# A change to a kernel

A Trainium2 kernel in raw Bass. Each change is traced through the code before it is run; then its result is given, and at the end why.

## The inputs

From the reference program:

~~~python
kernel_name = 'mk_vit_tower_d1_tok_img1024_r4_b16b6e'
~~~

The reference program's inputs, by name, type and shape:

~~~text
x: float32 [32, 3, 224, 224]
L0_tok_W: float32 [256, 588]
L0_tok_b: float32 [256]
L0_attn_wq: float32 [256, 256]
L0_attn_wk: float32 [256, 64]
L0_attn_wv: float32 [256, 64]
L0_attn_wo: float32 [256, 256]
L0_ffn_clip_x: float32 [1]
L0_ffn_clip_down: float32 [1]
L0_ffn_w_gate: float32 [704, 256]
L0_ffn_w_up: float32 [704, 256]
L0_ffn_w_down: float32 [256, 704]
~~~

## The kernel

This version passes the check below. Parts that the changes do not touch are left out, as marked.

~~~python
from contextlib import ExitStack
import numpy as np
import concourse.bass as bass
from concourse import mybir
F32 = mybir.dt.float32
BF16 = mybir.dt.bfloat16
FP16 = mybir.dt.float16
INT8 = mybir.dt.int8
ALU = mybir.AluOpType
ACT = mybir.ActivationFunctionType
AX = mybir.AxisListType
P = 128
IMAGES, CHANNELS, PATCH, GRID = 32, 3, 14, 16
TOKENS = GRID * GRID
TB = TOKENS // P
D = 256
DC = D // P
K_PATCH = CHANNELS * PATCH * PATCH
KC = -(-(K_PATCH + 1) // P)
K_LAST = K_PATCH + 1 - (KC - 1) * P
HEADS, KV, HD = 16, 4, 16
GROUPS = HEADS // KV
QK = HEADS + KV
QKV_COLS = (HEADS + 2 * KV) * HD
I = 704
IM = -(-I // P)
IH = I - (IM - 1) * P
EPS = 1e-5
# ... lines 29 to 32 left out
W_UNIT = 64.0
# ... lines 34 to 38 left out
GT = 512
# ... lines 40 to 45 left out
class Image:
    def __init__(self, pair, offset):
        self.pair, self.offset = pair, offset
        self.known = isinstance(pair, int)
        self.n = 2 * pair + offset
        self.parity = offset % 2
        self.half = pair + offset // 2
    def __add__(self, k):
        return Image(self.pair, self.offset + k)
    def exists(self):
        return not self.known or 0 <= self.n < IMAGES
FIRST_LOOPED, LOOPED_PAIRS = 4, (IMAGES - 8) // 2
LEAD_IN = [Image(0, n) for n in range(-2, FIRST_LOOPED)]
LEAD_OUT = [Image(0, n) for n in range(FIRST_LOOPED + 2 * LOOPED_PAIRS, IMAGES + 1)]
def over_images(eng, step):
    for x in LEAD_IN:
        step(x)
    with eng.Fori(0, LOOPED_PAIRS) as i:
        step(Image(i, FIRST_LOOPED))
        step(Image(i, FIRST_LOOPED + 1))
    for x in LEAD_OUT:
        step(x)
def wait(eng, sem, value):
# ... lines 69 to 78 stand in the diff
            return ctx.enter_context(nc.semaphore(name))
        def sb(name, shape, dt):
            return ctx.enter_context(nc.sbuf_tensor(name, shape, dt))
        act_all = sb("act_all", [P, NG * A_COLS], F32)
        wg_t = sb("wg_t", [P, DC, I], BF16)[:, :, :]
        wu_t = sb("wu_t", [P, DC, I], BF16)[:, :, :]
        wd_t = sb("wd_t", [P, IM, D], BF16)
        w_scale = sb("w_scale", [P, 2 * IM + DC], F32)
        down_row = sb("down_row", [P, D], F32)
# ... lines 88 to 97 left out
        def part(cols, dt=F32, rows=P):
            words = cols if dt == F32 else cols // 2
            view = act_all[0:rows, at[0]:at[0] + words]
            at[0] += words
            assert at[0] <= H_AT
            return view if dt == F32 else view.bitcast(dt)
        xt = [part(KC * TOKENS).rearrange("p (c t) -> p c t", c=KC) for _ in range(2)]
        x_parts = [part(2 * KC * TOKENS, FP16).rearrange("p (s c t) -> p s c t", s=2, c=KC) for _ in range(2)]
        we = part(2 * KC * D, FP16).rearrange("p (s c e) -> p s c e", s=2, c=KC)
        wqkv = part(2 * DC * QKV_COLS, FP16).rearrange("p (s c e) -> p s c e", s=2, c=DC)
        wo = part(2 * DC * D, FP16).rearrange("p (s c e) -> p s c e", s=2, c=DC)
        raw = act_all[:, NG * A_COLS - KC * D - DC * QKV_COLS - DC * D:NG * A_COLS]
# ... lines 110 to 117 stand in the diff
        qk = part(TB * QK * HD).rearrange("p (b h d) -> p b h d", b=TB, h=QK)
        qk_of_qkv = qkv[:, :, 0:QK * HD].rearrange("p b (h d) -> p b h d", h=QK)
        rope_s = part(2 * TB * HD).rearrange("p (s b h d) -> p s b h d", s=2, b=TB, h=1)
        stack = part(TB * QK * 64, FP16).rearrange("p (b h k) -> p b h k", b=TB, h=QK)
        max_stack = part(TB * QK * 32, FP16).rearrange("p (b h k) -> p b h k", b=TB, h=QK)
        max_op = part(5 * TOKENS, FP16).rearrange("p (g t) -> p g t", g=5)
        q_op = [part(8 * TOKENS, FP16).rearrange("p (g t) -> p g t", g=8) for _ in range(2)]
        k_op = [part(2 * TOKENS, FP16).rearrange("p (g t) -> p g t", g=2) for _ in range(2)]
# ... lines 126 to 128 left out
        o_sb = part(GROUPS * TOKENS).rearrange("p (g t) -> p g t", g=GROUPS)
        on = part(TB * D).rearrange("p (b e) -> p b e", b=TB)
        on_t = part(2 * DC * TOKENS, FP16).rearrange("p (s c t) -> p s c t", s=2, c=DC)
        h1 = [part(TB * D).rearrange("p (b e) -> p b e", b=TB) for _ in range(2)]
        eye_f = part(P)
# ... lines 134 to 139 left out
        mv = part(TB * 2).rearrange("p (b s) -> p b s", b=TB)
        var = part(TB)
        rstd = part(TB)
# ... lines 143 to 156 left out
        ones = part(P)
# ... lines 158 to 168 left out
        pair = [ctx.enter_context(nc.psum_tensor(f"pair{k}", [P, 1024], F32)) for k in range(4)]
        bank = [pair[k // 2][:, 512 * (k % 2):512 * (k % 2 + 1)] for k in range(8)]
        shared = bank[0:2]
        st_bank = bank[2:4]
        max_bank = bank[4:6]
        o_bank = bank[6:8]
# ... lines 175 to 178 left out
        consts_ready = sem("consts_ready")
        prep = sem("prep")
        weights_quantised = sem("weights_quantised")
        weights_turned = sem("weights_turned")
        weights_ready = sem("weights_ready")
        xt_loaded = [sem("xt_loaded0"), sem("xt_loaded1")]
        weights_high = sem("weights_high")
# ... lines 186 to 199 stand in the diff
        qk_ready = sem("qk_ready")
        high_ready = sem("high_ready")
        low_ready = sem("low_ready")
        stack_copied = sem("stack_copied")
# ... lines 204 to 248 left out
        def fence(eng):
            eng.sem_inc(waits_passed, 1)
        def h_of(img, tb=None):
            if tb is None:
                return h_all[:, bass.ds(img.n * (TB * D), TB * D)]
            return h_all[:, bass.ds(img.n * (TB * D) + tb * D, D)]
        block = ctx.enter_context(nc.Block())
        @block.sync
        def _(sp):
            def load_x(par, n):
                sp.dma_start(xt[par], x_t[n]).then_inc(xt_loaded[par], 16)
            sp.dma_start(raw_we, w_emb).then_inc(emb_loaded, 16)
            load_x(0, 0)
            sp.dma_start(eye_f, eye).then_inc(consts_loaded, 16)
            sp.dma_start(tri_f, tri).then_inc(consts_loaded, 16)
            sp.dma_start(small[:, 0:2], clips).then_inc(consts_loaded, 16)
            sp.dma_start(raw_wqkv, w_qkv).then_inc(consts_loaded, 16)
            sp.dma_start(rope_s.rearrange("p s b h d -> p s b (h d)"), rope).then_inc(consts_loaded, 16)
            load_x(1, 1)
            sp.dma_start(raw_wo, w_o).then_inc(consts_loaded, 16)
            for natural, w in ((gate_n, w_gate), (up_n, w_up)):
                full = (IM - 1) * P
                sp.dma_start(natural[:, 0:IM - 1, :],
                             w[0:full, :].rearrange("(m p) e -> p m e", p=P)).then_inc(ffn_loaded, 16)
                for half in range(2):
                    sp.dma_start(natural[IH * half:IH * (half + 1), IM - 1, :],
                                 w[full:I, :]).then_inc(ffn_loaded, 16)
            def store_h1(n, k):
                sp.wait_ge(read["out"], n + 1)
# ... lines 278 to 295 stand in the diff
                if g == 0:
                    sp.wait_ge(xq_first_ready, 1)
                else:
                    sp.wait_ge(xq_ready, g)
                if g >= 2:
                    sp.wait_ge(up_done, (g - 1) * IM)
                sp.dma_start_transpose(xq_t[k].rearrange("p b c t -> p (b c) t"),
# ... lines 303 to 305 left out
            for k in range(2):
                sp.wait_ge(xq_turned[k], 8 * NG)
            sp.wait_ge(act_ready, len(DVE_M) * NG)
            sp.wait_ge(act_by_pool, len(POOL_M) * NG)
            def load_g(g, slot):
                sp.dma_start(h_in[slot], out_grp[:, g]).then_inc(g_loaded[slot], 16)
            def store_g(turn, slot, load=True):
                g = 4 * turn + slot
                sp.wait_ge(y_ready, g + 1)
                sp.dma_start(out_grp[:, g], h_in[slot]).then_inc(y_stored[slot], 16)
                if load:
                    other = (slot + 2) % 4
                    sp.wait_ge(y_stored[other], 16 * (turn if slot < 2 else turn + 1))
# ... lines 319 to 328 left out
            for slot in range(4):
                sp.wait_ge(y_stored[slot], 16 * (NG // 4))
        @block.tensor
        def _(pe):
            def take_bank(x, job):
                at = JOBS.index(job)
                back = 2
                while True:
                    turn, place = divmod(at - back, len(JOBS))
                    kind, nth = JOBS[place]
                    img = x + (ROLE[kind] + turn)
                    if img.exists():
                        wait(pe, read[kind], img.n * PER_IMAGE[kind] + (nth + 1))
                        break
                    back += 2
                    if turn < -3:
                        break
# ... lines 346 to 352 stand in the diff
                    pe.wait_ge(x_high_ready, z.n + 1)
                    pe.wait_ge(x_low_ready, z.n + 1)
                xs = x_parts[z.parity]
# ... lines 356 to 385 stand in the diff
            def max_turn(x, tb):
                y = x + 1
                b = take_bank(x, ("max_t", tb))
                if tb == 0:
                    pe.wait_ge(high_ready, y.n * 2 + 2)
                    pe.wait_ge(low_ready, y.n + 1)
                for g in range(5):
                    mm = pe.transpose(b[:, g * 64:(g + 1) * 64].bitcast(FP16),
                                      max_stack[:, tb, 4 * g:4 * g + 4, :].rearrange("p h k -> p (h k)"), eye_h)
                mm.then_inc(done["max_t"], 1)
            def stack_turn(x, y, part_):
                if part_ == 0:
                    b = take_bank(x, ("stack_t", 0))
# ... lines 399 to 405 left out
                for k, p in enumerate(pairs):
                    for tb in range(TB):
                        o = (k * TB + tb) * 64
                        mm = pe.transpose(b[:, o:o + 64].bitcast(FP16),
                                          stack[:, tb, 2 * p:2 * p + 2, :].rearrange("p h k -> p (h k)"), eye_h)
                mm.then_inc(done["stack_t"], 1)
            def unit_pair(x, p):
                y = x + 1
                qt, kt = UNIT_TILES[p // 2]
                if p == 0:
                    pe.wait_ge(read["max_t"], y.n * 2 + 1)
                    wait(pe, read["stack_t"], y.n * 3)
                if p == 2:
                    pe.wait_ge(read["max_t"], y.n * 2 + 2)
                wait(pe, unit_reduced, y.n * PAIRS_U + p)
# ... lines 421 to 425 left out
                for g in range(GROUPS):
                    for j in range(2):
                        kv = 2 * (p % 2) + j
                        rows = slice(32 * kv, 32 * kv + 32)
                        mm = pe.matmul(max_bank[j][:, g * P:(g + 1) * P], max_op[rows, g, qt * P:(qt + 1) * P],
                                       max_op[rows, 4, kt * P:(kt + 1) * P],
                                       start=(qt != kt), stop=True, skip_group_check=True)
                mm.then_inc(unit_scored, 1)
            def score_pair(x, i):
                if i == 0:
                    pe.wait_ge(read["stack_t"], x.n * 3 + 2)
# ... lines 437 to 443 left out
                for rows, b in zip(halves, st_bank):
                    mm = pe.matmul(b[:, TOKENS:3 * P], k[rows, kp, P:TOKENS], q[rows, i, P:TOKENS],
                                   start=True, stop=True)
                mm.then_inc(scored, 1)
            def attend(x, g):
# ... lines 449 to 460 left out
                for kv in range(KV):
                    mm = pe.matmul(b[32 * kv:32 * kv + 32, cols + P:cols + TOKENS], v[:, 1, kv, :],
# ... lines 463 to 465 left out
            def o_turn(x, tb):
# ... lines 467 to 470 left out
                for g in range(GROUPS):
                    mm = pe.transpose(b[:, g * P:(g + 1) * P], o_sb[:, g, tb * P:(tb + 1) * P], eye_f)
                mm.then_inc(done["o_t"], 1)
            def on_turn(x):
                w = x + -1
                b = take_bank(x, ("on_t", 0))
                pe.wait_ge(read["o_t"], w.n * 2 + 2)
                for c in range(DC):
                    for tb in range(TB):
                        mm = pe.transpose(b[:, (c * TB + tb) * P:(c * TB + tb + 1) * P],
                                          on[:, tb, c * P:(c + 1) * P], eye_f)
                mm.then_inc(done["on_t"], 1)
            def out_project(x):
                w = x + -1
                b = take_bank(x, ("out", 0))
                pe.wait_ge(read["on_t"], w.n + 1)
                for tb in range(TB):
                    for c in range(DC):
                        for sx, sw in PARTS:
                            mm = pe.matmul(b[:, tb * D:(tb + 1) * D], on_t[:, sx, c, tb * P:(tb + 1) * P],
                                           wo[:, sw, c, :], start=(c == 0 and (sx, sw) == PARTS[0]),
                                           stop=(c == DC - 1 and (sx, sw) == PARTS[-1]))
                mm.then_inc(done["out"], 1)
            def turn_weights(k):
                if k == 0:
                    pe.wait_ge(exp_done, IMAGES * PAIRS_S)
                    pe.wait_ge(read["stack_t"], IMAGES * 3)
                    pe.wait_ge(o_copied, IMAGES * 2)
                    pe.wait_ge(weights_quantised, 1)
                if k < 2:
                    for c in range(DC):
                        for m in range(IM):
                            rows = P if m < IM - 1 else IH
                            mm = pe.transpose(bank[2 + 2 * k + c][:, m * 64:m * 64 + rows // 2].bitcast(BF16),
                                              (gate_q, up_q)[k][0:rows, m, c * P:(c + 1) * P],
                                              eye_b[0:rows, 0:rows])
                else:
                    for m in range(IM):
                        for c in range(DC):
                            at_ = ((m % 4) * DC + c) * 64
                            b = bank[6 + m // 4]
# ... lines 512 to 514 left out
                            else:
                                for half in range(2):
                                    pe.transpose(b[IH * half:IH * half + IH, at_:at_ + 64].bitcast(BF16),
                                                 down_q[:, c, m * P:I], eye_b[:, :])
                    for c in range(DC):
# ... lines 520 to 525 stand in the diff
                if z:
                    patch(x, 0)
                if w:
                    attend(x + -1, 3)
                if X:
                    stack_turn(x, x, 1)
                if z:
                    patch(x, 1)
# ... lines 534 to 544 left out
                    unit_pair(x, 0)
                if X:
                    score_pair(x, 2)
                if w:
# ... lines 549 to 556 stand in the diff
                    score_pair(x, 3)
                if y:
                    unit_pair(x, 1)
                if X:
# ... lines 561 to 598 left out
            def gate_up(half, k):
                g = 2 * half + k
                pe.wait_ge(xq_turned[k], 16 * half + 16)
                xs = xq_t[k]
                for m in range(IM):
                    slot = m % 3
                    for b, w, signal in ((bank[2 + slot], wg_t, gate_done), (bank[5 + slot], wu_t, up_done)):
                        if signal is gate_done:
                            wait(pe, silu_ready, g * IM + (m - 2))
                        elif m in POOL_M:
                            wait(pe, up_copied, g * len(POOL_M) + POOL_M.index(m))
                        else:
                            wait(pe, act_ready, g * len(DVE_M) + (DVE_M.index(m) - 1))
                        if m < IM - 1:
                            for c in range(DC):
                                mm = pe.matmul(b[:, :], w[:, c, m * P:(m + 1) * P], xs[:, :, c, :],
                                               start=(c == 0), stop=(c == DC - 1))
                        else:
                            for half_ in range(2):
                                for c in range(DC):
                                    mm = pe.matmul(b[IH * half_:IH * (half_ + 1), 0:GT // 2], w[:, c, m * P:I],
                                                   xs[:, half_ * (GTT // 2):(half_ + 1) * (GTT // 2), c, :],
                                                   start=(c == 0), stop=(c == DC - 1))
                        mm.then_inc(signal, 1)
# ... lines 623 to 633 left out
            def down(g, k):
                if not isinstance(g, int) or g >= 2:
                    pe.wait_ge(down_scaled, g - 1)
                for m in range(IM):
                    if m % 3 == 0:
                        pe.wait_ge(aq_ready, g * 2 + (m // 3 + 1))
                    for t in range(GTT):
# ... lines 641 to 644 left out
                        else:
                            rows, o = slice(IH * (t // 2), IH * (t // 2) + IH), m * GT + (t % 2) * P
                            lhs, rhs = aq[k][rows, o:o + P], wd_t[rows, m, :]
                        mm = pe.matmul(b, lhs, rhs, start=(m == 0 and t % 2 == 0), stop=(m == IM - 1),
                                       skip_group_check=True)
                mm.then_inc(down_done, 1)
            down(0, 0)
            down(1, 1)
            with pe.Fori(1, NG // 2) as i:
                down(2 * i, 0)
# ... lines 655 to 686 stand in the diff
                wait(act, pv_done, y.n * 4 - 4)
                act.activation(v_aug[y.parity][:, :, :, 0:HD],
                               qkv[:, :, QK * HD:QKV_COLS].rearrange("p b (h d) -> p b h d", h=KV),
                               ACT.Copy).then_inc(v_ready, 1)
            def high(x):
                z = x + 2
                act.wait_ge(qk_ready, z.n + 1)
                wait(act, done["max_t"], z.n * 2)
                wait(act, stack_copied, z.n * 2)
                wait(act, stack_high, z.n)
                act.activation(max_stack[:, :, :, 0:16], qk[:, :, :, :], ACT.Copy).then_inc(high_ready, 1)
                act.activation(max_stack[:, :, HEADS:QK, 16:32], qk[:, :, HEADS:QK, :],
                               ACT.Copy).then_inc(high_ready, 1)
            def high_again(x):
                y = x + 1
                act.wait_ge(high_ready, y.n * 2 + 1)
                wait(act, done["stack_t"], y.n * 3)
                act.activation(stack[:, :, 0:HEADS, 32:48], max_stack[:, :, 0:HEADS, 0:16],
                               ACT.Copy).then_inc(stack_high, 1)
            def max_turned(x):
                y = x + 1
                act.wait_ge(done["max_t"], y.n * 2 + 2)
                act.wait_ge(read["max_t"], y.n * 2 + 1)
                act.activation(max_op[:, :, P:TOKENS],
                               shared[JOBS.index(("max_t", 1)) % 2][:, 0:320].bitcast(FP16).rearrange(
                                   "p (g t) -> p g t", g=5), ACT.Copy).then_inc(read["max_t"], 1)
            def stacked(y, k):
                act.wait_ge(done["stack_t"], y.n * 3 + (k + 1))
                if k == 0:
                    wait(act, scored, y.n * PAIRS_S - PAIRS_S)
                    act.activation(k_op[y.parity].rearrange("p g t -> p (g t)"),
                                   shared[JOBS.index(("stack_t", 0)) % 2][:, 0:256].bitcast(FP16),
                                   ACT.Copy).then_inc(read["stack_t"], 1)
                else:
                    act.activation(q_op[y.parity][:, 4 * (k - 1):4 * k, :].rearrange("p g t -> p (g t)"),
                                   max_bank[k - 1][:, :].bitcast(FP16), ACT.Copy).then_inc(read["stack_t"], 1)
            def exp_pair(x, i):
                act.wait_ge(scored, x.n * PAIRS_S + (i + 1))
                if i % 2 == 0:
                    wait(act, pv_done, x.n * 4 + (i // 2 - 1))
                o = 2 * i % 8
                act.activation(probs[:, o:o + 2, 0:3, :].rearrange("p h k s -> p h (k s)"),
                               pair[1][:, :].rearrange("p (h c) -> p h c", h=2)[:, :, 0:3 * P],
                               ACT.Exp, scale=SCALE).then_inc(exp_done, 1)
            def o_copy(img, b):
                act.wait_ge(pv_done, img.n * 4 + (2 * b + 2))
                if b == 0:
                    wait(act, done["o_t"], img.n * 2)
                act.activation(o_sb[:, 2 * b:2 * b + 2, :].rearrange("p g t -> p (g t)"), o_bank[b][:, :],
                               ACT.Copy).then_inc(o_copied, 1)
            def on_turned(x):
                w = x + -1
                act.wait_ge(done["on_t"], w.n + 1)
                wait(act, done["out"], w.n)
                act.activation(on_t[:, 0].rearrange("p c t -> p (c t)"), shared[JOBS.index(("on_t", 0)) % 2][:, :],
                               ACT.Copy).then_inc(on_high_ready, 1)
            act.wait_ge(emb_loaded, 16)
            act.activation(we[:, 0], raw_we, ACT.Copy, scale=W_UNIT).then_inc(weights_high, 1)
# ... lines 745 to 750 stand in the diff
            act.wait_ge(consts_ready, 1)
            def step(x):
                v, z, y, w = (x + 3).exists(), (x + 2).exists(), (x + 1).exists(), (x + -1).exists()
# ... lines 754 to 765 stand in the diff
                    exp_pair(x, 1)
                if y:
                    max_turned(x)
                    values(x)
                if X:
                    exp_pair(x, 2)
                if y:
# ... lines 773 to 780 stand in the diff
                    stacked(x + 1, 0)
                if X:
                    exp_pair(x, 4)
                if z:
# ... lines 785 to 803 left out
            def widen_first():
                act.wait_ge(x_first_quantised, 1)
                act.activation(xq[0].rearrange("p t e -> p (t e)"), x8[0], ACT.Copy).then_inc(xq_first_ready, 1)
            def copy_up(g, m):
                j = POOL_M.index(m)
                act.wait_ge(up_done, g * IM + (m + 1))
                wait(act, act_by_pool, g * len(POOL_M) + (j - 1))
                act.activation(up_sb[j], bank[5 + m % 3][:, :], ACT.Copy, scale=gate_scale[:, IM + m:IM + m + 1]
                               ).then_inc(up_copied, 1)
            def pass_b(half, k):
                g = 2 * half + k
                for m in range(IM):
                    cols = GT if m < IM - 1 else GT // 2
                    act.wait_ge(gate_done, g * IM + (m + 1))
                    if m in POOL_M:
                        wait(act, act_by_pool, g * len(POOL_M) + POOL_M.index(m))
                    else:
                        wait(act, act_ready, g * len(DVE_M) + (DVE_M.index(m) - 1))
                    act.activation(silu[m % 3][:, 0:cols], bank[2 + m % 3][:, 0:cols], ACT.Silu,
                                   scale=gate_scale[:, m:m + 1]).then_inc(silu_ready, 1)
# ... lines 824 to 832 left out
            def widen(g, k):
                for half, (lo, hi) in enumerate(A_HALVES):
                    if isinstance(g, int) and g == 0:
                        act.wait_ge(a_quantised, 2)
                    else:
                        act.wait_ge(a_quantised, g * 2 + (half + 1))
                    if half == 0 and (not isinstance(g, int) or g >= 2):
                        act.wait_ge(down_done, g - 1)
                    act.activation(aq[k][:, lo:hi], q8[k][:, lo:hi], ACT.Copy).then_inc(aq_ready, 1)
# ... lines 842 to 847 left out
        def _(pool):
# ... lines 849 to 854 left out
            def rotate(x):
                z = x + 2
                pool.wait_ge(read["qkv"], z.n * 2 + 2)
                wait(pool, qk_ready, z.n)
                pool.tensor_tensor(rot_a, qk_of_qkv, rope_s[:, 0].to_broadcast([P, TB, QK, HD]),
                                   ALU.mult).then_inc(rot_a_ready, 1)
            def rotate_cross(x):
                z = x + 2
                pool.wait_ge(read["qkv"], z.n * 2 + 2)
                wait(pool, qk_ready, z.n)
                for half in range(2):
                    to = slice(8 * half, 8 * half + 8)
                    of = slice(8 - 8 * half, 16 - 8 * half)
                    op = pool.tensor_tensor(rot_b[:, :, :, to], qk_of_qkv[:, :, :, of],
                                            rope_s[:, 1, :, :, to].to_broadcast([P, TB, QK, 8]), ALU.mult)
# ... lines 870 to 872 left out
            def add_rotated(x):
                z = x + 2
                wait(pool, high_ready, z.n * 2)
                wait(pool, low_ready, z.n)
                wait(pool, stack_copied, z.n * 2)
                pool.wait_ge(rot_b_ready, z.n + 1)
                pool.wait_ge(rot_a_ready, z.n + 1)
                pool.tensor_tensor(flat(qk), flat(rot_a), flat(rot_b), ALU.add).then_inc(qk_ready, 1)
            def x_low(v):
# ... lines 882 to 896 stand in the diff
                    mask(x, 2)
                    mask(x, 3)
                if v:
# ... lines 900 to 917 left out
            def quantise_x(g):
# ... lines 919 to 923 left out
                pool.tensor_scalar(x8[k], h_all[:, g * GTT * D:(g + 1) * GTT * D], small[:, 7:8], 0.0,
                                   ALU.mult, ALU.add).then_inc(x_quantised, 1)
# ... lines 926 to 932 left out
            def multiply(g, m):
# ... lines 934 to 937 left out
                pool.tensor_tensor(act_all[:, o:o + GT], up_sb[j], silu[m % 3], ALU.mult).then_inc(act_by_pool, 1)
# ... lines 939 to 941 left out
            for k in range(2):
                pool.wait_ge(h1_stored[k], 8 * IMAGES)
# ... lines 944 to 951 left out
        def _(dve):
# ... lines 953 to 957 left out
            def weights_low(nth, parts, raw_):
                dve.wait_ge(weights_high, nth)
                flat_ = "p c e -> p (c e)"
                dve.scalar_tensor_tensor(parts[:, 1].rearrange(flat_), raw_.rearrange(flat_), W_UNIT,
                                         parts[:, 0].rearrange(flat_), ALU.mult, ALU.subtract).then_inc(
# ... lines 963 to 971 left out
            weights_low(1, we, raw_we)
            dve.wait_ge(x_high_ready, 1)
            dve.tensor_tensor(x_parts[0][:, 1], xt[0], x_parts[0][:, 0], ALU.subtract).then_inc(x_low_ready, 1)
            dve.wait_ge(consts_loaded, CONSTS)
            dve.tensor_copy(eye_b[:, :], eye_f)
            dve.tensor_copy(eye_k[:, :], eye_f)
# ... lines 978 to 983 stand in the diff
            link(dve.tensor_scalar(small[:, 6:8], small[:, 2:4], 1.0, QMAX, ALU.add, ALU.mult))
            link(dve.reciprocal(small[:, 10:12], small[:, 6:8]))
            FFN = ((gate_n, gate_q, IM), (up_n, up_q, IM), (down_n, down_q, DC))
            def quantise_weights(k):
                natural, q, tiles = FFN[k]
                dve.wait_ge(ffn_loaded, FFN_WEIGHTS)
                of = slice(IM * k, IM * k + tiles)
                link(dve.tensor_reduce(w_scale[:, of], natural, AX.X, ALU.max, apply_absolute_value=True))
                link(dve.tensor_scalar(w_scale[:, of], w_scale[:, of], 1.0 / QMAX, None, ALU.mult))
                link(dve.reciprocal(w_inv[:, of], w_scale[:, of]))
# ... lines 994 to 1003 left out
            def low(x):
                z = x + 2
                dve.wait_ge(high_ready, z.n * 2 + 1)
                dve.tensor_tensor(max_stack[:, :, 0:HEADS, 16:32], qk[:, :, 0:HEADS, :],
                                  max_stack[:, :, 0:HEADS, 0:16], ALU.subtract).then_inc(low_ready, 1)
            def fill_stack(x):
                y = x + 1
                dve.wait_ge(high_ready, y.n * 2 + 2)
                dve.wait_ge(low_ready, y.n + 1)
                wait(dve, done["stack_t"], y.n * 3)
                dve.tensor_copy(stack[:, :, :, 0:32], max_stack).then_inc(stack_copied, 1)
                dve.tensor_tensor(stack[:, :, HEADS:QK, 32:48], qk[:, :, HEADS:QK, :],
                                  max_stack[:, :, HEADS:QK, 0:16], ALU.subtract).then_inc(stack_copied, 1)
            def max_turned(x):
                y = x + 1
                dve.wait_ge(done["max_t"], y.n * 2 + 1)
                wait(dve, unit_scored, y.n * PAIRS_U)
                dve.tensor_copy(max_op[:, :, 0:P],
                                shared[JOBS.index(("max_t", 0)) % 2][:, 0:320].bitcast(FP16).rearrange(
                                    "p (g t) -> p g t", g=5)).then_inc(read["max_t"], 1)
            def reduce_pair(x, p):
                y = x + 1
                to = [row_max[:, 0, :], row_max1[:, 0, :], row_max1[:, 1, :]][p // 2]
                first = 2 * (p % 2)
                dve.wait_ge(unit_scored, y.n * PAIRS_U + (p + 1))
                dve.tensor_reduce(to.rearrange("p (g k) -> p k g", g=GROUPS)[:, first:first + 2, :],
# ... lines 1030 to 1034 left out
                dve.tensor_tensor(row_max[:, 1, :], row_max1[:, 0, :], row_max1[:, 1, :], ALU.max).then_inc(
                    max_merged, 1)
            def maxima_to_stack(x):
                y = x + 1
# ... lines 1039 to 1044 stand in the diff
                fence(dve)
                for tb in range(TB):
                    dve.bn_stats(stats[:, tb, :], h_of(z, tb)).then_inc(stats_done, 1)
            def norm_moments(x):
                z = x + 2
                dve.wait_ge(stats_done, z.n * 5 + 2)
                fence(dve)
                for tb in range(TB):
                    dve.bn_aggr(mv[:, tb, :], stats[:, tb, :]).then_inc(stats_done, 1)
# ... lines 1054 to 1069 stand in the diff
                o = shared[JOBS.index(("o_t", tb)) % 2][:, :].rearrange("p (h d) -> p h d", h=HEADS)
                dve.reciprocal(sums[:, tb], o[:, :, HD:HD + 1]).then_inc(sums_ready, 1)
            def o_normalise(x, tb):
                w = x + -1
                o = shared[JOBS.index(("o_t", tb)) % 2][:, :].rearrange("p (h d) -> p h d", h=HEADS)
                dve.wait_ge(sums_ready, w.n * 2 + (tb + 1))
                if tb == 0:
                    wait(dve, done["on_t"], w.n)
                dve.tensor_tensor(on[:, tb, :].rearrange("p (h d) -> p h d", h=HEADS), o[:, :, 0:HD],
                                  sums[:, tb].to_broadcast([P, HEADS, HD]),
                                  ALU.mult).then_inc(read["o_t"], 1)
            def residual(x):
                w = x + -1
                wait(dve, h1_stored[w.parity], w.half * 16)
                dve.wait_ge(done["out"], w.n + 1)
                fence(dve)
# ... lines 1086 to 1096 stand in the diff
                dve.tensor_tensor(on_t[:, 1].rearrange("p c t -> p (c t)"), shared[JOBS.index(("on_t", 0)) % 2][:, :],
                                  on_t[:, 0].rearrange("p c t -> p (c t)"), ALU.subtract).then_inc(read["on_t"], 1)
            def norm2_stats(x):
                w = x + -1
                dve.wait_ge(read["out"], w.n + 1)
                fence(dve)
                for tb in range(TB):
                    dve.bn_stats(stats2[:, tb, :], h1[w.parity][:, tb, :]).then_inc(stats2_done, 1)
            def norm2_moments(x):
                w = x + -1
                dve.wait_ge(stats2_done, w.n * 5 + 2)
                fence(dve)
                for tb in range(TB):
                    dve.bn_aggr(mv2[:, tb, :], stats2[:, tb, :]).then_inc(stats2_done, 1)
            def norm2_var(x):
                w = x + -1
                dve.wait_ge(stats2_done, w.n * 5 + 4)
                dve.tensor_scalar(var2, mv2[:, :, 1], EPS, None, ALU.add).then_inc(var2_ready, 1)
                dve.engine_nop().then_inc(stats2_done, 1)
            def normalise2(x):
                w = x + -1
                dve.wait_ge(rstd2_ready, w.n + 1)
                for tb in range(TB):
                    dve.tensor_scalar(h_of(w, tb), h1[w.parity][:, tb, :], mv2[:, tb, 0:1], rstd2s[:, tb:tb + 1],
                                      ALU.subtract, ALU.mult).then_inc(xn2_ready, 1)
            def peak_of(x):
                w = x + -1
                dve.wait_ge(xn2_ready, w.n * 2 + 2)
                fence(dve)
                dve.tensor_reduce(peak[:, bass.ds(w.n, 1)], h_of(w), AX.X, ALU.max,
                                  apply_absolute_value=True).then_inc(peak_ready, 1)
# ... lines 1128 to 1133 stand in the diff
                if z:
                    norm_moments(x)
                    norm_var(x)
                if y:
                    fill_stack(x)
                if w:
# ... lines 1140 to 1154 stand in the diff
                if y:
                    reduce_pair(x, 1)
                    reduce_pair(x, 2)
                if y:
# ... lines 1159 to 1181 left out
            dve.wait_ge(peak_ready, IMAGES)
            dve.tensor_reduce(small[:, 4:5], peak[:, 0:IMAGES], AX.X, ALU.max).then_inc(scales, 1)
# ... lines 1184 to 1188 left out
            dve.tensor_scalar(x8[0], h_all[:, 0:GTT * D], small[:, 7:8], QMAX, ALU.mult, ALU.min).then_inc(
                x_first_quantised, 1)
            dve.tensor_scalar(gate_scale[:, :], w_scale[:, 0:2 * IM], small[:, 6:7], None, ALU.mult).then_inc(
# ... lines 1192 to 1195 left out
            dve.tensor_copy(down_row[:, :], bank[7][:, D:2 * D]).then_inc(weights_ready, 1)
            def product(g, m):
# ... lines 1198 to 1200 left out
                dve.scalar_tensor_tensor(act_all[:, bass.ds(g * A_COLS + m * GT, cols)],
                                         bank[5 + m % 3][:, 0:cols], gate_scale[:, IM + m:IM + m + 1],
                                         silu[m % 3][:, 0:cols], ALU.mult, ALU.mult).then_inc(act_ready, 1)
# ... lines 1204 to 1272 left out
def kernel(**inputs):
# ... lines 1274 to 1282 left out
    we = np.concatenate([w.T, b[None, :], np.zeros((pad, D), w.dtype)], 0).reshape(KC, P, D).transpose(1, 0, 2)
    def by_rows(m):
        return m.reshape(DC, P, -1).transpose(1, 0, 2)
    wqkv = by_rows(np.concatenate([a["L0_attn_wq"], a["L0_attn_wk"], a["L0_attn_wv"]], 1))
    clips = np.concatenate([a["L0_ffn_clip_x"], a["L0_ffn_clip_down"]])[None, :].repeat(P, 0)
    half = HD // 2
# ... lines 1289 to 1308 left out
~~~

## The check

Each version is built for the chip and then run in the instruction-level simulator with its race detector on. The run must end, and the outputs must be finite and agree with the reference within bounds. A version can fail by a data race, a semaphore race, a deadlock, NaN or inf, wrong values, a read of memory that it has not written, or a refusal by the build. The simulator fills memory that was never written with NaN and refuses most reads of bytes that still belong to an earlier tile. The race detector takes semaphore waits and drains, with what follows from them, as order. Queue order serves between TensorE's matmuls and transposes, except in the row-tile case below; on another engine it does not order a compute instruction's write after an earlier compute instruction's read, whatever the distance. It also counts as data races, when nothing orders them, two engines on one PSUM bank and 32-partition quadrant, reads included; two matmuls from different row tiles of one tiling mode into one bank and quadrant; and two Pool instructions in which different Q7 cores both read or both write the same 16 partitions, the cores being counted from each operand's start partition. A wait on an engine's compute instruction covers its earlier compute instructions. Most reads of SBUF or PSUM bytes last written under another tensor's name are refused, padding included.

## Change 1, to the kernel above

~~~diff
--- before.py
+++ after.py
@@ -69,10 +69,10 @@
     if isinstance(value, int) and value <= 0:
         return
     eng.wait_ge(sem, value)
-JOBS = [("patch", 0), ("patch", 1), ("max_t", 0), ("max_t", 1), ("o_t", 0), ("o_t", 1), ("x_t", 0),
+JOBS = [("patch", 1), ("max_t", 0), ("max_t", 1), ("o_t", 0), ("o_t", 1),
         ("stack_t", 0), ("qkv", 0), ("qkv", 1), ("on_t", 0), ("out", 0)]
-ROLE = {"patch": 2, "x_t": 2, "qkv": 2, "max_t": 1, "stack_t": 1, "o_t": -1, "on_t": -1, "out": -1}
-PER_IMAGE = {"patch": 2, "x_t": 1, "qkv": 2, "max_t": 2, "stack_t": 3, "o_t": 2, "on_t": 1, "out": 1}
+ROLE = {"patch": 2, "qkv": 2, "max_t": 1, "stack_t": 1, "o_t": -1, "on_t": -1, "out": -1}
+PER_IMAGE = {"patch": 2, "qkv": 2, "max_t": 2, "stack_t": 3, "o_t": 2, "on_t": 1, "out": 1}
 def vit_layer(nc, x_t, w_emb, w_qkv, w_o, w_gate, w_up, w_down, clips, rope, eye, tri, out):
     with ExitStack() as ctx:
         def sem(name):
@@ -110,8 +110,8 @@
         raw_we = raw[:, 0:KC * D].rearrange("p (c e) -> p c e", c=KC)
         raw_wqkv = raw[:, KC * D:KC * D + DC * QKV_COLS].rearrange("p (c e) -> p c e", c=DC)
         raw_wo = raw[:, KC * D + DC * QKV_COLS:KC * D + DC * QKV_COLS + DC * D].rearrange("p (c e) -> p c e", c=DC)
-        xn = part(TB * D).rearrange("p (b e) -> p b e", b=TB)
-        xn_t = part(2 * DC * TOKENS, FP16).rearrange("p (s c t) -> p s c t", s=2, c=DC)
+        h_parts = part(2 * TB * D, FP16).rearrange("p (s e) -> p s e", s=2)
+        h_t = part(2 * DC * TOKENS, FP16).rearrange("p (s b c t) -> p s b c t", s=2, b=TB, c=DC)
         qkv = part(TB * QKV_COLS).rearrange("p (b e) -> p b e", b=TB)
         rot_a = part(TB * QK * HD).rearrange("p (b h d) -> p b h d", b=TB, h=QK)
         rot_b = part(TB * QK * HD).rearrange("p (b h d) -> p b h d", b=TB, h=QK)
@@ -186,14 +186,16 @@
         weights_split = sem("weights_split")
         x_high_ready = sem("x_high_ready")
         x_low_ready = sem("x_low_ready")
-        xn_high_ready = sem("xn_high_ready")
         on_high_ready = sem("on_high_ready")
         done = {k: sem(f"{k}_done") for k in ROLE}
         read = {k: sem(f"{k}_read") for k in ROLE}
         stats_done = sem("stats_done")
         var_ready = sem("var_ready")
         rstd_ready = sem("rstd_ready")
-        xn_ready = sem("xn_ready")
+        h_high_ready = sem("h_high_ready")
+        h_turned = [sem("h_turned0"), sem("h_turned1")]
+        centre_done = sem("centre_done")
+        centred = sem("centred")
         v_ready = sem("v_ready")
         rot_a_ready = sem("rot_a_ready")
         rot_b_ready = sem("rot_b_ready")
@@ -278,18 +280,25 @@
                 sp.dma_start(out_rows[:, bass.ds(n, 1)] if not isinstance(n, int) else out_rows[:, n:n + 1],
                              h1[k].rearrange("p (a t) e -> p a t e", a=1)).then_inc(h1_stored[k], 16)
             sp.dma_start(down_n, w_down.rearrange("(c p) i -> p c i", p=P)).then_inc(ffn_loaded, 16)
-            for n in (2, 3):
+            def next_x(n):
                 sp.wait_ge(x_high_ready, n - 1)
                 sp.wait_ge(x_low_ready, n - 1)
                 load_x(n % 2, n)
-            with sp.Fori(2, IMAGES // 2) as i:
-                for k in range(2):
-                    sp.wait_ge(x_high_ready, 2 * i + (k - 1))
-                    sp.wait_ge(x_low_ready, 2 * i + (k - 1))
-                    load_x(k, 2 * i + k)
-                    store_h1(2 * i + (k - 4), k)
-            for n in range(IMAGES - 4, IMAGES):
-                store_h1(n, n % 2)
+            def turn_h(n):
+                sp.wait_ge(h_high_ready, n + 1)
+                sp.wait_ge(read["patch"], n * 2 + 2)
+                if n > 0:
+                    sp.wait_ge(done["qkv"], n * 2)
+                sp.dma_start_transpose(h_t.rearrange("p s b c t -> p (s b c) t"),
+                                       h_parts.rearrange("p s e -> p (s e)")).then_inc(h_turned[n % 2], 16)
+            next_x(2)
+            for n in range(-2, IMAGES + 1):
+                if n + 2 < IMAGES:
+                    turn_h(n + 2)
+                if n + 5 < IMAGES:
+                    next_x(n + 5)
+                if n >= 1:
+                    store_h1(n - 1, (n - 1) % 2)
             for k in range(2):
                 sp.wait_ge(h1_stored[k], 8 * IMAGES)
             def turn_x(g, k):
@@ -346,7 +355,9 @@
                 return shared[at % 2]
             def patch(x, tb):
                 z = x + 2
-                b = take_bank(x, ("patch", tb))
+                b = shared[JOBS.index(("patch", 1)) % 2][:, tb * D:(tb + 1) * D]
+                if tb == 0:
+                    take_bank(x, ("patch", 1))
                 if x.known and z.n == 0 and tb == 0:
                     pe.wait_ge(weights_split, 1)
                 if tb == 0:
@@ -356,30 +367,20 @@
                 for c in range(KC):
                     k = P if c < KC - 1 else K_LAST
                     for sx, sw in PARTS:
-                        mm = pe.matmul(b[:, 0:D], xs[0:k, sx, c, tb * P:(tb + 1) * P], we[0:k, sw, c, :],
+                        mm = pe.matmul(b, xs[0:k, sx, c, tb * P:(tb + 1) * P], we[0:k, sw, c, :],
                                        start=(c == 0 and (sx, sw) == PARTS[0]),
                                        stop=(c == KC - 1 and (sx, sw) == PARTS[-1]))
-                mm.then_inc(done["patch"], 1)
-            def x_turn(x):
-                z = x + 2
-                b = take_bank(x, ("x_t", 0))
-                pe.wait_ge(xn_ready, z.n + 1)
-                if x.known and z.n == 0:
-                    pe.wait_ge(consts_ready, 1)
-                for c in range(DC):
-                    for tb in range(TB):
-                        mm = pe.transpose(b[:, (c * TB + tb) * P:(c * TB + tb + 1) * P],
-                                          xn[:, tb, c * P:(c + 1) * P], eye_f)
-                mm.then_inc(done["x_t"], 1)
+                if tb == TB - 1:
+                    mm.then_inc(done["patch"], 1)
             def project(x, tb):
                 z = x + 2
                 b = take_bank(x, ("qkv", tb))
-                pe.wait_ge(read["x_t"], z.n + 1)
+                pe.wait_ge(h_turned[z.parity], z.half * 16 + 16)
                 if x.known and z.n == 0 and tb == 0:
                     pe.wait_ge(weights_split, 3)
                 for c in range(DC):
                     for sx, sw in PARTS:
-                        mm = pe.matmul(b[:, 0:QKV_COLS], xn_t[:, sx, c, tb * P:(tb + 1) * P], wqkv[:, sw, c, :],
+                        mm = pe.matmul(b[:, 0:QKV_COLS], h_t[:, sx, tb, c, :], wqkv[:, sw, c, :],
                                        start=(c == 0 and (sx, sw) == PARTS[0]),
                                        stop=(c == DC - 1 and (sx, sw) == PARTS[-1]))
                 mm.then_inc(done["qkv"], 1)
@@ -520,6 +521,13 @@
                         mm = pe.matmul(bank[7][:, D + c * P:D + (c + 1) * P], ones, down_diag[:, c, :],
                                        start=True, stop=True, skip_group_check=True)
                 mm.then_inc(weights_turned, 1)
+            def centre_weights():
+                pe.wait_ge(consts_ready, 1)
+                for c in range(DC):
+                    mm = pe.matmul(bank[2][:, 0:QKV_COLS], ones, raw_wqkv[:, c, :], start=(c == 0),
+                                   stop=(c == DC - 1))
+                mm.then_inc(centre_done, 1)
+            centre_weights()
             def step(x):
                 z, y, w = (x + 2).exists(), (x + 1).exists(), (x + -1).exists()
                 X = x.exists()
@@ -549,8 +557,6 @@
                     o_turn(x, 1)
                 if x.known and x.n == IMAGES:
                     turn_weights(0)
-                if z:
-                    x_turn(x)
                 if y:
                     stack_turn(x, x + 1, 0)
                 if X:
@@ -655,32 +661,29 @@
                 down(2 * i + 1, 1)
         @block.scalar
         def _(act):
-            def embedded(x, tb):
+            def embedded(x):
                 z = x + 2
-                act.wait_ge(done["patch"], z.n * 2 + (tb + 1))
+                act.wait_ge(done["patch"], z.n + 1)
+                wait(act, h_turned[z.parity - 1], (z + -1).half * 16 + 16)
                 fence(act)
-                act.activation(h_of(z, tb), shared[JOBS.index(("patch", tb)) % 2][:, 0:D],
-                               ACT.Copy, scale=1.0 / W_UNIT).then_inc(read["patch"], 1)
+                b = shared[JOBS.index(("patch", 1)) % 2]
+                act.activation(h_parts[:, 0], b[:, :], ACT.Copy, scale=1.0 / W_UNIT).then_inc(h_high_ready, 1)
+                act.activation(h_of(z), b[:, :], ACT.Copy, scale=1.0 / W_UNIT).then_inc(read["patch"], 1)
             def x_high(x):
                 v = x + 3
                 act.wait_ge(xt_loaded[v.parity], v.half * 16 + 16)
-                wait(act, done["patch"], v.n * 2 - 2)
+                wait(act, done["patch"], v.n - 1)
                 act.activation(x_parts[v.parity][:, 0], xt[v.parity], ACT.Copy).then_inc(x_high_ready, 1)
-            def x_turned(x):
-                z = x + 2
-                act.wait_ge(done["x_t"], z.n + 1)
-                wait(act, done["qkv"], z.n * 2)
-                act.activation(xn_t[:, 0].rearrange("p c t -> p (c t)"), shared[JOBS.index(("x_t", 0)) % 2][:, :],
-                               ACT.Copy).then_inc(xn_high_ready, 1)
             def projected(x, tb):
                 z = x + 2
                 act.wait_ge(done["qkv"], z.n * 2 + (tb + 1))
                 if tb == 0:
+                    act.wait_ge(rstd_ready, z.n + 1)
                     wait(act, rot_a_ready, z.n)
                     wait(act, rot_b_ready, z.n)
                     wait(act, v_ready, z.n)
                 act.activation(qkv[:, tb, :], shared[JOBS.index(("qkv", tb)) % 2][:, 0:QKV_COLS],
-                               ACT.Copy, scale=1.0 / W_UNIT).then_inc(read["qkv"], 1)
+                               ACT.Copy, scale=rstd[:, tb:tb + 1]).then_inc(read["qkv"], 1)
             def values(x):
                 y = x + 1
                 act.wait_ge(read["qkv"], y.n * 2 + 2)
@@ -745,6 +748,7 @@
             act.wait_ge(xt_loaded[0], 16)
             act.activation(x_parts[0][:, 0], xt[0], ACT.Copy).then_inc(x_high_ready, 1)
             act.wait_ge(consts_loaded, CONSTS)
+            act.wait_ge(centred, 1)
             act.activation(wqkv[:, 0], raw_wqkv, ACT.Copy, scale=W_UNIT).then_inc(weights_high, 1)
             act.activation(wo[:, 0], raw_wo, ACT.Copy, scale=W_UNIT).then_inc(weights_high, 1)
             act.activation(small[:, 2:4], small[:, 0:2], ACT.Exp, scale=-1.0).then_inc(sig_ready, 1)
@@ -754,12 +758,10 @@
                 X = x.exists()
                 if X:
                     stacked(x, 1)
-                if z:
-                    embedded(x, 0)
                 if w:
                     o_copy(x + -1, 1)
                 if z:
-                    embedded(x, 1)
+                    embedded(x)
                 if X:
                     exp_pair(x, 0)
                     stacked(x, 2)
@@ -773,8 +775,6 @@
                     high_again(x)
                 if v:
                     x_high(x)
-                if z:
-                    x_turned(x)
                 if X:
                     exp_pair(x, 3)
                 if y:
@@ -882,15 +882,17 @@
                 pool.wait_ge(x_high_ready, v.n + 1)
                 pool.tensor_tensor(x_parts[v.parity][:, 1], xt[v.parity], x_parts[v.parity][:, 0],
                                    ALU.subtract).then_inc(x_low_ready, 1)
-            def power(ready, n, to, of, signal):
+            def power(ready, n, to, of, signal, rows=None):
                 pool.wait_ge(ready, n + 1)
+                if rows is not None:
+                    wait(pool, rows, n * 2)
                 pool.tensor_tensor(to, of, neg_half, ALU.pow).then_inc(signal, 1)
             pool.wait_ge(consts_ready, 1)
             def step(x):
                 v, z, w = (x + 3).exists(), (x + 2).exists(), (x + -1).exists()
                 X = x.exists()
                 if z:
-                    power(var_ready, (x + 2).n, rstd, var, rstd_ready)
+                    power(var_ready, (x + 2).n, rstd, var, rstd_ready, read["qkv"])
                 if X:
                     mask(x, 0)
                     mask(x, 1)
@@ -978,6 +980,11 @@
             dve.tensor_copy(eye_h, eye_f)
             link(dve.tensor_copy(tri_b, tri_f))
             dve.engine_nop().then_inc(consts_ready, 1)
+            dve.wait_ge(centre_done, 1)
+            for c in range(DC):
+                op = dve.scalar_tensor_tensor(raw_wqkv[:, c, :], bank[2][:, 0:QKV_COLS], -1.0 / D, raw_wqkv[:, c, :],
+                                              ALU.mult, ALU.add)
+            op.then_inc(centred, 1)
             weights_low(2, wqkv, raw_wqkv)
             weights_low(3, wo, raw_wo)
             dve.wait_ge(sig_ready, 1)
@@ -1039,6 +1046,11 @@
                 dve.wait_ge(max_merged, y.n + 1)
                 dve.tensor_scalar(stack[:, :, 0:HEADS, 48], row_max, 1.0 / M_UNIT, None, ALU.mult).then_inc(
                     max_ready, 1)
+            def h_low(x):
+                z = x + 2
+                dve.wait_ge(h_high_ready, z.n + 1)
+                dve.scalar_tensor_tensor(h_parts[:, 1], shared[JOBS.index(("patch", 1)) % 2][:, :], 1.0 / W_UNIT,
+                                         h_parts[:, 0], ALU.mult, ALU.subtract).then_inc(read["patch"], 1)
             def norm_stats(x):
                 z = x + 2
                 dve.wait_ge(read["patch"], z.n * 2 + 2)
@@ -1054,16 +1066,9 @@
             def norm_var(x):
                 z = x + 2
                 dve.wait_ge(stats_done, z.n * 5 + 4)
-                dve.tensor_scalar(var, mv[:, :, 1], EPS, None, ALU.add).then_inc(var_ready, 1)
+                wait(dve, rstd_ready, z.n)
+                dve.tensor_scalar(var, mv[:, :, 1], EPS, W_UNIT * W_UNIT, ALU.add, ALU.mult).then_inc(var_ready, 1)
                 dve.engine_nop().then_inc(stats_done, 1)
-            def normalise(x):
-                z = x + 2
-                dve.wait_ge(rstd_ready, z.n + 1)
-                wait(dve, done["x_t"], z.n)
-                for tb in range(TB):
-                    op = dve.tensor_scalar(xn[:, tb, :], h_of(z, tb), mv[:, tb, 0:1], rstd[:, tb:tb + 1],
-                                           ALU.subtract, ALU.mult)
-                op.then_inc(xn_ready, 1)
             def o_sums(x, tb):
                 w = x + -1
                 dve.wait_ge(done["o_t"], w.n * 2 + (tb + 1))
@@ -1086,11 +1091,6 @@
                 dve.scalar_tensor_tensor(h1[w.parity].rearrange("p b e -> p (b e)"),
                                          shared[JOBS.index(("out", 0)) % 2][:, :], 1.0 / W_UNIT, h_of(w),
                                          ALU.mult, ALU.add).then_inc(read["out"], 1)
-            def xn_low(x):
-                z = x + 2
-                dve.wait_ge(xn_high_ready, z.n + 1)
-                dve.tensor_tensor(xn_t[:, 1].rearrange("p c t -> p (c t)"), shared[JOBS.index(("x_t", 0)) % 2][:, :],
-                                  xn_t[:, 0].rearrange("p c t -> p (c t)"), ALU.subtract).then_inc(read["x_t"], 1)
             def on_low(x):
                 w = x + -1
                 dve.wait_ge(on_high_ready, w.n + 1)
@@ -1128,6 +1128,7 @@
             def step(x):
                 z, y, w = (x + 2).exists(), (x + 1).exists(), (x + -1).exists()
                 if z:
+                    h_low(x)
                     norm_stats(x)
                 if y:
                     max_turned(x)
@@ -1140,15 +1141,11 @@
                     o_sums(x, 0)
                 if w:
                     o_normalise(x, 0)
-                if z:
-                    normalise(x)
                 if w:
                     o_sums(x, 1)
                     o_normalise(x, 1)
                 if y:
                     reduce_pair(x, 0)
-                if z:
-                    xn_low(x)
                 if x.known and x.n == -2:
                     quantise_weights(0)
                     quantise_weights(1)
~~~

### Trace

1. Hunks in order.
 - JOBS drops ("patch",0) and ("x_t",0), leaving 10 entries; ROLE and PER_IMAGE lose x_t.
 - Buffers: xn and xn_t become h_parts (fp16, [P,2,512]) and h_t (fp16, [P,2,2,2,128]).
 - Semaphores: xn_high_ready, xn_ready, x_t done/read go; h_high_ready, h_turned[2], centre_done, centred come.
 - SP: an unrolled loop of turn_h (DMA transpose), next_x, store_h1.
 - PE: both patch halves go in one bank, x_turn is removed, project reads h_t, centre_weights uses bank[2].
 - ACT: embedded does two activations over the whole bank, x_turned is removed, projected scales by rstd, the wqkv split waits for centred.
 - Pool: power gains a wait on read["qkv"].
 - DVE: centring of raw_wqkv, new h_low, norm_var scaled by W_UNIT squared, normalise and xn_low removed.

2. Space. xn was 512 words and xn_t 512 words; h_parts is 2*512 fp16 = 512 words and h_t 1024 fp16 = 512 words. The total does not move, so H_AT is no concern. Semaphores: xn_high_ready, xn_ready and four x_t ones... correction in the count: done and read give x_t one each, so four go and five come. Growth is one; the total stands partly in unprinted lines.

3. Bank rotation. Indices now: patch 0, max_t 1 and 2, o_t 3 and 4, stack_t 5, qkv 6 and 7, on_t 8, out 9. shared[at % 2] gives patch bank 0, max_t0 bank 1, max_t1 bank 0, o_t0 bank 1, o_t1 bank 0, stack_t bank 1, qkv0 bank 0, qkv1 bank 1, on_t bank 0, out bank 1. With ten entries the parity holds across steps. patch at x: at-2 = -2, divmod(-2,10) = (-1,8), on_t with image x-2, wait read["on_t"] >= x-1. That is what `on_low` of the previous step produces. At x=-2 no predecessor exists and the loop ends. At x=-1, on_t and earlier roles fall away until back=4: qkv0 of image 0, read >= 1. max_t1 goes back to ("patch",1), image x+2, read["patch"] >= (x+2)*2+2, so both readers are waited for.

4. Do two start groups in one bank damage each other? patch(x,0) writes columns 0..255 and finishes before patch(x,1) starts with start=True. The Trainium skill's PSUM page says the flag clears bits, not data, so the finished half stays. One increment on tb=1 gives done["patch"] = n+1 per image; embedded waits z.n+1 and x_high waits v.n-1, that is image v-2. These agree.

5. Deadlock on SP? next_x(2) needs x_high_ready 1, made before the loop. n=-2: turn_h(0) needs h_high_ready 1 and read["patch"] 2; next_x(3) needs x_high 2, which ACT does in step -2 (v=1). n=1: turn_h(3) needs done["qkv"] 6, from step 0; next_x(6) needs x_high 5, image 4 in step 1; store_h1(0) needs read["out"] 1, from step 1. The last trip, n=32, only stores image 31. No trip asks for work of a later step.

6. h_parts and h_t reuse. embedded waits h_turned[z.parity-1]: parity 0 gives index -1, the second semaphore; for z=0 half is -1, value 0, skipped; z=1 waits h_turned[0] >= 16; z=2 waits h_turned[1] >= 16. So the previous transpose has finished before the high half is rewritten, and h_low follows h_high_ready. h_t is rewritten after done["qkv"] >= 2n. The transpose flattens (s,b,c) into 8 blocks of 128, matching h_t[:, s, b, c, :], and fp16 into SBUF is legal by the DMA page.

7. Centring. centre_weights waits consts_ready, which DVE raises after consts_loaded, so raw_wqkv is there. The writer of `ones` is left out. DVE reads bank[2] as the one PSUM input and writes raw_wqkv in place; ACT waits centred before splitting, and weights_low(2) waits weights_high 2. Column means are removed from the weight, so uncentred h gives the centred projection.

8. rstd. var = (var+EPS)*4096, to the power -0.5, equals rstd/64, the old 1/W_UNIT included. projected waits rstd_ready z.n+1. Pool waits read["qkv"] >= 2n before overwriting rstd; norm_var waits rstd_ready >= n before overwriting var. These orders are closed.

9. Now the readers of the patch bank. ACT:
 `act.activation(h_parts[:, 0], b[:, :], ...).then_inc(h_high_ready, 1)`
 `act.activation(h_of(z), b[:, :], ...).then_inc(read["patch"], 1)`
 DVE h_low:
 `dve.wait_ge(h_high_ready, z.n + 1)`
 then scalar_tensor_tensor over `shared[JOBS.index(("patch", 1)) % 2][:, :]`, which is the same bank 0, all 128 partitions. Is the second activation ordered against h_low? h_high_ready rises when the first activation finishes; that wait covers ACT's earlier instructions, and h_of comes later. ACT waits for nothing of DVE's between its two activations; DVE waits for nothing else before h_low. The only count the second activation raises is read["patch"], and norm_stats waits on that after h_low.

10. First trip, z=0: done["patch"] = 1, ACT runs activation one, h_high_ready = 1. ACT then starts the 512-column h_of read of bank 0 while DVE, at the head of its step, starts its 512-column read of bank 0. Two engines, one bank, all four quadrants, both reads, nothing between them. The PSUM page says ScalarE read with VectorE read collides and mostly returns wrong data; the check counts it as a data race, reads included. The removed x_turned/xn_low pair had a single ACT read ahead of the DVE read, so there the wait covered it.

11. Could something else order them? fence(act) is a sem_inc on waits_passed before both activations, and orders neither. A middle trip, z=10, has the same picture: h_high_ready >= 11 releases DVE while ACT's h_of for image 10 is still to run. The same holds at z=31.

12. read["patch"] as a semaphore race: ACT and DVE each add one, but every wait is for 2n+2, and PE's max_t1 wait, or qkv0's at x=-2, stands before the next patch. No wait can be met by a foreign increment.

13. Weighing. Space, bank rotation, SP order, transposes and arithmetic are consistent. The concurrent ACT and DVE reads of shared bank 0 occur for every image, from the first, on any schedule the printed waits allow. No build refusal or deadlock shows ahead of it. The forecast is a data race through a PSUM bank conflict between `embedded`'s second activation and `h_low`.

Verdict before the run: it fails with a data race (chance of passing: 4 in 100).

### Result

The version failed with a data race.

~~~text
PsumBankConflict: PSUM bank conflict (core 0): DVE READ(pair0) and the earlier Activation READ(pair0) both use PSUM bank 0, partitions 0-31, and nothing orders them: the earlier instruction is Activation instruction #7 and engine DVE is only synchronized with Activation instructions through #6.
Prior Instruction I-3698 : ACT Activation out=[dt.float32@act_all_set+28672:[[45056, 128], [1, 512]]] in=[dt.float32@pair0_set:[[1024, 128], [1, 512]], 0, 0.015625, 0] func=ActivationFunctionType.Copy  update:S[patch_read]++1
Current Instruction I-5421 : DVE TensorScalarPtr wait:S[h_high_ready]>=1 out=[dt.float16@act_all_set+15872:[[90112, 128], [1, 512]]] in=[dt.float32@pair0_set:[[1024, 128], [1, 512]], 0.015625, dt.float16@act_all_set+15360:[[90112, 128], [1, 512]]] op0=AluOpType.mult reverse0=False op1=AluOpType.subtract reverse1=False apply_transpose=False is_tensor_scalar_addr=False is_scalar_tensor_tensor=True is_tensor_tensor_scan=False negate_second_output=False  update:S[patch_read]++1
~~~

## Trying a fix

Steps 9 and 10 found this fault: I-3698, Activation #7, is the `h_of` read that raises `patch_read`; I-5421 is `h_low`, released by `h_high_ready` at #6. The repair must raise `h_high_ready` after both reads; swapping the two activations does so without another semaphore.

~~~diff
--- before.py
+++ after.py
@@ -668,6 +668,6 @@
                 fence(act)
                 b = shared[JOBS.index(("patch", 1)) % 2]
+                act.activation(h_of(z), b[:, :], ACT.Copy, scale=1.0 / W_UNIT).then_inc(read["patch"], 1)
                 act.activation(h_parts[:, 0], b[:, :], ACT.Copy, scale=1.0 / W_UNIT).then_inc(h_high_ready, 1)
-                act.activation(h_of(z), b[:, :], ACT.Copy, scale=1.0 / W_UNIT).then_inc(read["patch"], 1)
             def x_high(x):
                 v = x + 3
~~~

With the swap, `h_high_ready` comes from the later activation, so the wait in `h_low` covers both ACT reads of bank 0. `read["patch"]` still reaches 2n+2 only after `h_low`, which guards the bank and `norm_stats`. No count or space total changes, and no wait is added that could deadlock. The remaining risk is a later fault hidden by this early stop, such as one resting on a left-out line; the printed orders look closed. Chance of passing: 84 in 100.

The patched version passed the check.

The pass confirms that `h_high_ready`, raised by the second of the two reads, holds `h_low` back far enough; the simulator alone shows it, as the patched version was not run on a chip. The patch cures the fault and adds no more order than needed: it gives up only the overlap of `h_low` with the second ScalarE read, which was the conflict itself. The printed lines show no second place to mend. Raising `h_high_ready` after both reads was not the only repair: a wait in `h_low` for `read["patch"]` at 2n+1, beside its wait on `h_high_ready`, would order the reads too.

## Why change 1 failed

The deciding rule stands in the check and on the Trainium skill's PSUM page: two engines on one bank and quadrant conflict, reads included. That page measured overlapping ScalarE and VectorE reads raising `PSUM_COLLISION`, mostly with wrong data, so on a chip the fault would be real when the reads overlap; this kernel on a chip is not run. Before the change `embedded` was the only printed reader of the patch results in PSUM.

The trace in hindsight. Steps 9 and 10 decided it, naming the second activation in `embedded` against `h_low` and tracing that the only count the former raises is `read["patch"]`. Step 13 overstated one point: the printed waits allow the two reads to overlap for every image but do not force it on every schedule; what holds on every schedule is that nothing orders them.

Step 7 rested on the left-out writer of `ones`. The patched version keeps the centring lines, the `rstd` scaling and the DMA transpose call as they were, so its pass settles those doubts, in the simulator only.

To carry over. When two engines use one PSUM bank and 32-partition quadrant, reads included, check that the order between them covers the last access of the engine that goes first, through that access's own signal or one on a later compute instruction or a drain of that engine; a semaphore raised by an earlier access leaves the last one free to collide.
